# A change to a kernel

A Trainium2 kernel in raw Bass. Each change is traced through the code before it is run; then its result is given, and at the end why.

## The inputs

From the reference program:

~~~python
kernel_name = 'mk_gnn_resnorm_d2_gnn_r8_3d297f'
~~~

The reference program's inputs, by name, type and shape:

~~~text
x: float32 [6250, 256]
src: int32 [100000]
dst: int32 [100000]
L0_gnn_Wq: float32 [256, 256]
L0_gnn_Wk: float32 [256, 256]
L0_gnn_Wv: float32 [256, 256]
L0_gnn_ln_g: float32 [256]
L0_gnn_ln_b: float32 [256]
L0_gnn_W1: float32 [256, 1024]
L0_gnn_b1: float32 [1024]
L0_gnn_prelu_alpha: float32 [1024]
L0_gnn_W2: float32 [1024, 256]
L0_gnn_b2: float32 [256]
L1_gnn_W: float32 [256, 256]
L1_gnn_b: float32 [256]
~~~

## The kernel

This version passes the check below. Parts that the changes do not touch are left out, as marked.

~~~python
from contextlib import ExitStack
import concourse.bass as bass
from concourse import mybir
ALU = mybir.AluOpType
ACT = mybir.ActivationFunctionType
AX = mybir.AxisListType
F32 = mybir.dt.float32
BF16 = mybir.dt.bfloat16
I32 = mybir.dt.int32
P = 128
N_NODES, F, HEADS = 6250, 256, 8
DH = F // HEADS
N_EDGES = 100000
HID = 4 * F
HC = HID // P
FC = F // P
BIG = 1.0e30
EPS = 1e-5
WINS = -(-N_NODES // P)
WINS_PAD = WINS + 1
NODES_PAD = WINS_PAD * P
NO_NODE = WINS * P
TILES = -(-N_EDGES // P)
TROWS = 112
TPR = -(-TILES // TROWS)
TILES_PAD = TROWS * TPR
CHUNKS = 16
GS = 4
RING = 4
LAP = GS * RING
SLOTS = -(-(TILES + WINS - 1) // (CHUNKS * GS)) * CHUNKS * GS
SLOTS_TAB = -(-SLOTS // P) * P
SC = SLOTS_TAB // P
LAPS = SLOTS // LAP
PER_CHUNK = SLOTS // CHUNKS
CPOS = PER_CHUNK * P
AW = F + HEADS + 1
assert SLOTS % LAP == 0 and SLOTS_TAB >= SLOTS + LAP and TILES_PAD >= TILES
def wait(eng, sem, value):
    if not isinstance(value, int) or value > 0:
        eng.wait_ge(sem, value)
# ... lines 42 to 46 left out
class Shared:
    def __init__(self, nc, life):
        self.nc, self.life = nc, life
    def sb(self, name, shape, dt, life):
        return life.enter_context(self.nc.sbuf_tensor(name, shape, dt))
    def ps(self, name, shape, dt, life):
        return life.enter_context(self.nc.psum_tensor(name, shape, dt))
    def sem(self, name):
        return self.life.enter_context(self.nc.semaphore(name))
def build(nc, x, xT, edges, wqkv, ln_g, ln_b, w1, b1, alpha, w2, b2, wT, bl, out):
    with ExitStack() as top:
# ... lines 58 to 60 left out
        e.k_rows = nc.dram_tensor("k_rows", (NODES_PAD, F), F32).ap()
        e.v_rows = nc.dram_tensor("v_rows", (NODES_PAD, F), F32).ap()
        e.x1_rows = nc.dram_tensor("x1_rows", (WINS * P, F), F32).ap()
        e.key_rows = nc.dram_tensor("key_rows", (SLOTS_TAB, P), F32).ap()
# ... lines 65 to 71 left out
        e.ident_f = e.sb("ident_f", [P, P], F32, top)
        e.ident_b = e.sb("ident_b", [P, P], BF16, top)
        e.eps_col = e.sb("eps_col", [P, 1], F32, top)
# ... lines 75 to 84 left out
        e.cnt_rec = e.sb("cnt_rec", [P, WINS], F32, top)
# ... lines 86 to 90 left out
        e.agg = e.sb("agg", [P, WINS_PAD * F], F32, top)
# ... lines 92 to 130 left out
        def _(sp):
            sp.dma_start(ed[:], e.edges.rearrange("(p t) c -> p t c", p=TROWS)).then_inc(ed_in, 16)
            sp.wait_ge(tab_d, 20)
            sp.dma_start(e.key_rows.rearrange("(c p) r -> p c r", p=P), key[:]).then_inc(key_out, 16)
            sp.wait_ge(key_out, 16)
# ... lines 136 to 173 left out
            def step(ins):
                done[0] += 1
                ins.then_inc(tab_d, 1)
                dve.wait_ge(tab_d, done[0])
# ... lines 178 to 250 left out
QB = 5
QLAPS = WINS_PAD // (2 * QB)
Q_SCALE = float(F) ** -0.5
def project(nc, e):
    assert WINS_PAD % (2 * QB) == 0 and Q_SCALE == 2.0 ** -4
    with ExitStack() as ctx:
# ... lines 257 to 276 left out
        def _(sp):
            def load(i, b):
                wait(sp, projected, (2 * i + b - 1) * QB)
                sp.dma_start(xt[:, b], xT_v[:, :, bass.ds((2 * i + b) * (QB * P), QB * P)]).then_inc(xt_in[b], 16)
            def store(i, b):
                sp.wait_ge(kv_copied, (2 * i + b + 1) * QB)
                sp.dma_start(k_v[:, bass.ds((2 * i + b) * QB, QB), :], kv_sb[:, b, :, 0:F]).then_inc(kv_stored[b], 16)
                sp.dma_start(v_v[:, bass.ds((2 * i + b) * QB, QB), :], kv_sb[:, b, :, F:2 * F]).then_inc(kv_stored[b], 16)
            def lap(i, last):
                for b in range(2):
                    store(i, b)
                    if not last:
                        load(i + 1, b)
            sp.dma_start(w_sb[:], e.wqkv.rearrange("(c p) n -> p c n", p=P)).then_inc(w_in, 16)
            load(0, 0)
            load(0, 1)
            laps(sp, lap, QLAPS)
            for b in range(2):
                sp.wait_ge(kv_stored[b], 32 * QLAPS)
        @block.tensor
        def _(pe):
            def lap(i, last):
                for b in range(2):
                    pe.wait_ge(xt_in[b], 16 * (i + 1))
                    for m in range(QB):
                        done = (2 * i + b) * QB + m
                        par = (b * QB + m) % 2
                        wait(pe, kv_copied, done - 1)
                        wait(pe, q_lo, done - 1)
                        for c in range(FC):
                            pe.matmul(ps_kv[:, par, :], xt[:, b, c, m * P:(m + 1) * P], w_sb[:, c, 0:2 * F],
                                      start=(c == 0), stop=(c == FC - 1))
                        for c in range(FC):
                            mm = pe.matmul(ps_q[:, par, 0:F], xt[:, b, c, m * P:(m + 1) * P], w_sb[:, c, 2 * F:],
                                           start=(c == 0), stop=(c == FC - 1))
                        mm.then_inc(projected, 1)
            pe.wait_ge(w_in, 16)
            laps(pe, lap, QLAPS)
        @block.scalar
        def _(act):
            def lap(i, last):
                for b in range(2):
                    wait(act, kv_stored[b], 32 * i)
                    for m in range(QB):
                        done = (2 * i + b) * QB + m
                        par = (b * QB + m) % 2
                        act.wait_ge(projected, done + 1)
                        act.activation(kv_sb[:, b, m, :], ps_kv[:, par, :], ACT.Copy).then_inc(kv_copied, 1)
                        act.activation(e.q_parts[:, bass.ds(done * (3 * F), F)], ps_q[:, par, 0:F], ACT.Copy,
                                       scale=Q_SCALE).then_inc(q_hi, 1)
            laps(act, lap, QLAPS)
        @block.vector
        def _(dve):
            def lap(i, last):
                for t in range(2 * QB):
                    done = 2 * QB * i + t
                    par = t % 2
                    at = done * (3 * F)
                    dve.wait_ge(q_hi, done + 1)
                    dve.scalar_tensor_tensor(q_rest[:, par], ps_q[:, par, 0:F], Q_SCALE,
                                             e.q_parts[:, bass.ds(at, F)], ALU.mult, ALU.subtract).then_inc(q_less_hi, 1)
                    dve.wait_ge(q_less_hi, done + 1)
                    dve.tensor_scalar(e.q_parts[:, bass.ds(at + F, F)], q_rest[:, par], 1.0, None,
                                      ALU.mult).then_inc(q_mid, 1)
                    dve.wait_ge(q_mid, done + 1)
                    dve.tensor_tensor(e.q_parts[:, bass.ds(at + 2 * F, F)], q_rest[:, par],
                                      e.q_parts[:, bass.ds(at + F, F)], ALU.subtract).then_inc(q_lo, 1)
            laps(dve, lap, QLAPS)
def edge_scores(nc, e):
    with ExitStack() as ctx:
# ... lines 347 to 363 left out
        def _(pool):
            def lap(i, last):
                for g in range(RING):
                    n = i * RING + g
                    pool.wait_ge(staged, n + 1)
                    wait(pool, multiplied, n - RING + 1)
                    pool.sem_inc(pool_turns, 1)
                    for j in range(GS):
                        pool.indirect_dma_start(out=k_buf[:, g, j, :], out_offset=None, in_=e.k_rows[:, :],
                                                in_offset=bass.IndirectOffsetOnAxis(ap=e.stage[:, g, j:j + 1], axis=0)
                                                ).then_inc(rows_in[g], 16)
            laps(pool, lap, LAPS)
        @block.scalar
        def _(act):
            def stage_group(i, g):
                act.activation(e.stage[:, g, :], e.src_idx[:, bass.ds(i * LAP + g * GS, GS)],
                               ACT.Copy).then_inc(staged, 1)
            def lap(i, last):
                for g in range(RING):
                    n = i * RING + g
                    act.wait_ge(hot_turned, n + 1)
                    wait(act, q_picked, n - 1)
                    act.activation(hot_t[:, g % 2], ps_hot[:, g % 2, 0:GS, :], ACT.Copy).then_inc(hot_t_copied, 1)
                    if g == 0:
                        wait(act, rows_in[RING - 1], 16 * GS * i)
                        stage_group(i, RING - 1)
                    elif not last:
                        act.wait_ge(rows_in[g - 1], 16 * GS * (i + 1))
                        stage_group(i + 1, g - 1)
            for g in range(RING - 1):
                stage_group(0, g)
            laps(act, lap, LAPS)
        @block.vector
        def _(dve):
            def make_hot(i, g):
                wait(dve, hot_turned, i * RING + g - RING + 1)
                for j in range(GS):
                    ins = dve.tensor_scalar(hot[:, g, j, :], e.iota_b[:],
                                            e.dst_loc[:, bass.ds(i * LAP + g * GS + j, 1)], None, ALU.is_equal)
                ins.then_inc(hot_made, 1)
            def lap(i, last):
                for g in range(RING):
                    n = i * RING + g
                    dve.wait_ge(rows_in[g], 16 * GS * (i + 1))
                    dve.wait_ge(q_picked, n + 1)
                    dve.tensor_tensor(prod[:, g % 2], k_buf[:, g], ps_q[:, g % 2], ALU.mult).then_inc(multiplied, 1)
                    if g < 2:
                        make_hot(i, g + 2)
                    elif not last:
                        make_hot(i + 1, g - 2)
                    dve.wait_ge(multiplied, n + 1)
                    dve.tensor_reduce(e.score[:, bass.ds(n * (GS * HEADS), GS * HEADS)],
                                      prod[:, g % 2].rearrange("p j (h d) -> p (j h) d", d=DH),
                                      AX.X, ALU.add).then_inc(scored, 1)
            make_hot(0, 0)
            make_hot(0, 1)
            laps(dve, lap, LAPS)
        @block.tensor
        def _(pe):
            win_regs = [pe.alloc_register(f"pick_at{j}") for j in range(GS)]
            def turn(i, g):
                n = i * RING + g
                pe.wait_ge(hot_made, n + 1)
                wait(pe, hot_t_copied, n - 1)
                for j in range(GS):
                    mm = pe.transpose(ps_hot[:, g % 2, j, :], hot[:, g, j, :], e.ident_b[:])
                mm.then_inc(hot_turned, 1)
            def lap(i, last):
                for g in range(RING):
                    n = i * RING + g
                    if g < RING - 1:
                        turn(i, g + 1)
                    elif not last:
                        turn(i + 1, 0)
                    pe.reg_load(win_regs, e.q_at[0:1, bass.ds(n * GS, GS)])
                    pe.wait_ge(hot_t_copied, n + 1)
                    wait(pe, multiplied, n - 1)
                    for j in range(GS):
                        at = pe.snap(win_regs[j], min_val=0, max_val=(WINS_PAD - 1) * 3 * F)
                        for part in range(3):
                            mm = pe.matmul(ps_q[:, g % 2, j, :], hot_t[:, g % 2, j, :],
                                           e.q_parts[:, bass.ds(at + part * F, F)],
                                           start=(part == 0), stop=(part == 2))
                    mm.then_inc(q_picked, 1)
            turn(0, 0)
            laps(pe, lap, LAPS)
def edge_softmax(nc, e):
    QUADS = PER_CHUNK // 4
    with ExitStack() as ctx:
        key = e.sb("key_t", [P, CPOS], F32, ctx)
        cut = e.sb("cut", [P, CPOS + 1], F32, ctx)
# ... lines 455 to 478 left out
        def _(sp):
            for h in range(HEADS):
                sp.dma_start(key[h * CHUNKS:(h + 1) * CHUNKS, :],
                             e.key_rows[0:SLOTS, :].rearrange("(c s) r -> c (s r)", c=CHUNKS)).then_inc(key_in, 16)
        @block.gpsimd
        def _(pool):
            for n in range(QUADS):
                pool.tensor_copy(packed[:, 4 * n:4 * n + 4], score_v[:, 4 * n:4 * n + 4]).then_inc(s_packed, 1)
        @block.tensor
        def _(pe):
            for n in range(QUADS):
                pe.wait_ge(s_packed, n + 1)
                if n >= 4:
                    pe.wait_ge(s_copied, n - 3)
                for j in range(4):
                    mm = pe.transpose(ps_t[:, n % 4, j, :], packed[:, 4 * n + j].rearrange("p h c -> p (h c)"),
                                      e.ident_f[:])
                mm.then_inc(s_turned, 1)
            pe.wait_ge(spread_made, 1)
            pe.matmul(ps_c[:, 0:4 * CHUNKS], e.head_eq[:], spread[:].rearrange("p a c -> p (a c)"),
                      start=True, stop=True).then_inc(spread_done, 1)
            pe.wait_ge(m_made, 1)
            pe.wait_ge(s_copied, QUADS)
            for n in range(QUADS):
                if n >= 4:
                    pe.wait_ge(m_taken, n - 3)
                for j in range(4):
                    mm = pe.transpose(ps_t[:, n % 4, j, :], score_t[:, (4 * n + j) * P:(4 * n + j + 1) * P],
                                      e.ident_f[:])
                mm.then_inc(m_turned, 1)
        @block.scalar
        def _(act):
            for n in range(QUADS):
                act.wait_ge(s_turned, n + 1)
                act.activation(score_t[:, 4 * n * P:4 * (n + 1) * P], ps_t[:, n % 4].rearrange("p j r -> p (j r)"),
                               ACT.Copy).then_inc(s_copied, 1)
            act.wait_ge(m_taken, QUADS)
            act.activation(e.score[:], e.score[:], ACT.Exp).then_inc(exp_done, 1)
        @block.vector
        def _(dve):
            done = [0]
            def step(ins):
                done[0] += 1
                ins.then_inc(chunk_d, 1)
                dve.wait_ge(chunk_d, done[0])
            dve.wait_ge(key_in, 16 * HEADS)
# ... lines 525 to 536 left out
            dve.tensor_tensor(spread[:], ends[:].unsqueeze(2).to_broadcast([P, 4, CHUNKS]),
                              e.chunk_sel[:].unsqueeze(1).to_broadcast([P, 4, CHUNKS]), ALU.mult).then_inc(spread_made, 1)
            dve.wait_ge(spread_done, 1)
            step(dve.tensor_copy(allc[:].rearrange("p a c -> p (a c)"), ps_c[:, 0:4 * CHUNKS]))
# ... lines 541 to 547 left out
            dve.tensor_tensor_scan(score_t[:, ::-1], cut[:, CPOS:0:-1], run[:, ::-1], edge_max[:, 1:2],
                                   ALU.add, ALU.max).then_inc(m_made, 1)
            for n in range(QUADS):
                dve.wait_ge(m_turned, n + 1)
                sv = score_v[:, 4 * n:4 * n + 4]
                dve.tensor_tensor(sv, sv, ps_t[:, n % 4].rearrange("p j (h c) -> p j h c", c=CHUNKS),
                                  ALU.subtract).then_inc(m_taken, 1)
def segment_sums(nc, e, what, rows, sums, width, sums_at):
    msg = what == "msg"
    with ExitStack() as ctx:
# ... lines 558 to 572 left out
        def _(pool):
            def lap(i, last):
                for g in range(RING):
                    n = i * RING + g
                    pool.wait_ge(staged, n + 1)
                    if msg:
                        wait(pool, weighed_made, n - RING + 1)
                    else:
                        wait(pool, summed, GS * (n - RING + 1))
                    pool.sem_inc(pool_turns, 1)
                    for j in range(GS):
                        pool.indirect_dma_start(out=r_buf[:, g, j, :], out_offset=None, in_=rows[:, :],
                                                in_offset=bass.IndirectOffsetOnAxis(ap=e.stage[:, g, j:j + 1], axis=0)
                                                ).then_inc(rows_in[g], 16)
            laps(pool, lap, LAPS)
        @block.scalar
        def _(act):
            def stage_group(i, g):
                act.activation(e.stage[:, g, :], e.src_idx[:, bass.ds(i * LAP + g * GS, GS)],
                               ACT.Copy).then_inc(staged, 1)
            def lap(i, last):
                for g in range(RING):
                    n = i * RING + g
                    if g == 0:
                        wait(act, rows_in[RING - 1], 16 * GS * i)
                        stage_group(i, RING - 1)
                    elif not last:
                        act.wait_ge(rows_in[g - 1], 16 * GS * (i + 1))
                        stage_group(i + 1, g - 1)
                    if msg:
                        wait(act, summed, GS * (n - 1))
                        act.activation(weighed[:, g % 2, :, F:F + HEADS],
                                       e.score[:, bass.ds(n * (GS * HEADS), GS * HEADS)].rearrange(
                                           "p (j h) -> p j h", h=HEADS), ACT.Copy).then_inc(exps_put, 1)
            for g in range(RING - 1):
                stage_group(0, g)
            laps(act, lap, LAPS)
        @block.vector
        def _(dve):
            at_regs = [dve.alloc_register(f"{what}_at{j}") for j in range(GS)]
            def make_hot(i, g, j):
                if j == 0:
                    wait(dve, summed, GS * (i * RING + g - 1))
                ins = dve.tensor_scalar(hot[:, g % 2, j, :], e.iota_f[:],
                                        e.dst_loc[:, bass.ds(i * LAP + g * GS + j, 1)], None, ALU.is_equal)
                ins.then_inc(hot_made, 1)
            def weigh(i, g):
                n = i * RING + g
                dve.wait_ge(rows_in[g], 16 * GS * (i + 1))
                wait(dve, summed, GS * (n - 1))
                dve.tensor_tensor(
                    weighed[:, g % 2, :, 0:F].rearrange("p j (h d) -> p j h d", d=DH),
                    r_buf[:, g].rearrange("p j (h d) -> p j h d", d=DH),
                    e.score[:, bass.ds(n * (GS * HEADS), GS * HEADS)].rearrange(
                        "p (j h) -> p j h", h=HEADS).unsqueeze(3).to_broadcast([P, GS, HEADS, DH]),
                    ALU.mult).then_inc(weighed_made, 1)
            def add(i, g, j):
                n = i * RING + g
                if j == 0:
                    dve.reg_load(at_regs, sums_at[0:1, bass.ds(n * GS, GS)])
                at = dve.snap(at_regs[j], min_val=0, max_val=(WINS_PAD - 1) * width)
                dve.wait_ge(summed, GS * n + j + 1)
                wait(dve, added, GS * n + j)
                dst = sums[:, bass.ds(at, width)]
                dve.tensor_tensor(dst, dst, ps_sum[:, g % 2, j, 0:width], ALU.add).then_inc(added, 1)
            def lap(i, last):
                for g in range(RING):
                    if msg:
                        weigh(i, g)
                    for j in range(GS):
                        if g < RING - 1:
                            make_hot(i, g + 1, j)
                        elif not last:
                            make_hot(i + 1, 0, j)
                        if g > 0:
                            add(i, g - 1, j)
                        elif not isinstance(i, int) or i > 0:
                            add(i - 1, RING - 1, j)
            dve.memset(sums[:], 0.0).then_inc(cleared, 1)
            if msg:
                dve.memset(weighed[:, :, :, AW - 1:AW], 1.0).then_inc(cleared, 1)
            dve.wait_ge(cleared, 2 if msg else 1)
            for j in range(GS):
                make_hot(0, 0, j)
            laps(dve, lap, LAPS)
            for j in range(GS):
                add(LAPS - 1, RING - 1, j)
        @block.tensor
        def _(pe):
            def lap(i, last):
                for g in range(RING):
                    n = i * RING + g
                    if msg:
                        pe.wait_ge(cleared, 2)
                        pe.wait_ge(exps_put, n + 1)
                        pe.wait_ge(weighed_made, n + 1)
                    else:
                        pe.wait_ge(rows_in[g], 16 * GS * (i + 1))
                    pe.wait_ge(hot_made, GS * (n + 1))
                    wait(pe, added, GS * (n - 1))
                    for j in range(GS):
                        data = weighed[:, g % 2, j, :] if msg else r_buf[:, g, j, :]
                        pe.matmul(ps_sum[:, g % 2, j, 0:width], hot[:, g % 2, j, :], data,
                                  start=True, stop=True).then_inc(summed, 1)
            laps(pe, lap, LAPS)
PAIRS = -(-WINS // 2)
NLAPS = (PAIRS - 1) // 2
assert 2 * NLAPS == PAIRS - 1 and WINS % 2 == 1
def pair_laps(eng, body):
    body(0, 0, 2)
    body(1, 1, 2)
    with eng.Fori(1, NLAPS) as i:
        body(2 * i, 0, 2)
        body(2 * i + 1, 1, 2)
    body(PAIRS - 1, 0, 1)
LN_STEPS = 7
def layer_norm(dve, step, dst, src, mv, stats, nw, settled, var_ready, std_ready, count):
    for w in range(nw):
        step(dve.bn_stats(stats[:, w, :], src[:, w, :]), w == nw - 1)
    dve.sem_inc(settled, 1)
    for w in range(nw):
        step(dve.bn_aggr(mv[:, w, 0:2], stats[:, w, :]), w == nw - 1)
    dve.sem_inc(var_ready, 1)
    dve.wait_ge(std_ready, count)
    step(dve.reciprocal(mv[:, 0:nw, 3:4], mv[:, 0:nw, 2:3]))
    for w in range(nw):
        step(dve.tensor_scalar(dst[:, w, :], src[:, w, :], mv[:, w, 0:1], mv[:, w, 3:4],
                               ALU.subtract, ALU.mult), w == nw - 1)
def root(act, mv, nw, eps_col, var_ready, std_ready, count):
    act.wait_ge(var_ready, count)
    act.activation(mv[:, 0:nw, 2:3], mv[:, 0:nw, 1:2], ACT.Sqrt, bias=eps_col).then_inc(std_ready, 1)
def node_ffn(nc, e):
    with ExitStack() as ctx:
        w1_sb = e.sb("w1_sb", [P, FC, HID], F32, ctx)
        w2_sb = e.sb("w2_sb", [P, HC, F], F32, ctx)
        cols = e.sb("cols", [P, 3, HC], F32, ctx)
        neg = e.sb("neg", [P, 2, HC], F32, ctx)
        rows = e.sb("rows", [P, 3, F], F32, ctx)
        x_in = e.sb("x_in", [P, 2, 2, F], F32, ctx)
        rst = e.sb("rst", [P, 2, 2, F], F32, ctx)
        rst_t = e.sb("rst_t", [P, 2, FC, 2 * P], F32, ctx)
        relu_p = e.sb("relu_p", [P, 4, 2 * P], F32, ctx)
        relu_n = e.sb("relu_n", [P, 4, 2 * P], F32, ctx)
        hid = e.sb("hid", [P, HC, 2 * P], F32, ctx)
        zr = e.sb("zr", [P, 2, HEADS], F32, ctx)
        t0 = e.sb("t0", [P, 2, F], F32, ctx)
        mv = e.sb("mv", [P, 2, 4], F32, ctx)
        stats = e.sb("stats", [P, 2, 6], F32, ctx)
        ps_tr = e.ps("ps_tr", [P, FC, 2 * P], F32, ctx)
        ps_h = e.ps("ps_h", [P, 4, 512], F32, ctx)
        ps_f = e.ps("ps_f", [P, 2, 512], F32, ctx)
        par_in = e.sem("par_in")
        x_ld = [e.sem("x_ld0"), e.sem("x_ld1")]
        vec_d = e.sem("vec_d")
        rst_made = e.sem("rst_made")
        rst_turned = e.sem("rst_turned")
        rst_copied = e.sem("rst_copied")
        hid_mm = e.sem("hid_mm")
        relu_d = e.sem("relu_d")
        hid_made = e.sem("hid_made")
        ffn_mm = e.sem("ffn_mm")
        x1_made = e.sem("x1_made")
        x1_out = e.sem("x1_out")
        neg_made = e.sem("neg_made")
        var_ready = e.sem("var_ready")
        settled = e.sem("settled")
        std_ready = e.sem("std_ready")
        block = ctx.enter_context(nc.Block())
# ... lines 741 to 744 left out
        def _(sp):
            sp.dma_start(w1_sb[:], e.w1.rearrange("(c p) n -> p c n", p=P)).then_inc(par_in, 16)
            sp.dma_start(w2_sb[:], e.w2.rearrange("(c p) n -> p c n", p=P)).then_inc(par_in, 16)
            for k, col in enumerate((e.b1, e.alpha)):
                sp.dma_start(cols[:, k, :], col).then_inc(par_in, 16)
            for k, row in enumerate((e.ln_g, e.ln_b, e.b2)):
                sp.dma_start(rows[:, k, :], row.to_broadcast([P, F])).then_inc(par_in, 16)
            def body(n, par, nw):
                wait(sp, x1_made, n - 1)
                sp.dma_start(x_in[:, par, 0:nw, :], x_v[:, bass.ds(2 * n, nw), :]).then_inc(x_ld[par], 16)
            pair_laps(sp, body)
        @block.gpsimd
        def _(pool):
            def body(n, par, nw):
                pool.wait_ge(x1_made, n + 1)
                pool.dma_start(x1_v[:, bass.ds(2 * n, nw), :], x1_s[:, bass.ds(2 * n, nw), :]).then_inc(x1_out, 16)
            pair_laps(pool, body)
            pool.wait_ge(x1_out, 16 * PAIRS)
        @block.vector
        def _(dve):
            done = [0]
            def pre(n, par, nw, step):
                a = e.acc[:, bass.ds(2 * n * AW, nw * AW)].rearrange("p (w a) -> p w a", a=AW)
                h = t0[:, 0:nw]
                step(dve.tensor_scalar(zr[:, 0:nw], a[:, :, F:F + HEADS], 0.5, None, ALU.max))
                step(dve.reciprocal(zr[:, 0:nw], zr[:, 0:nw]))
                step(dve.tensor_tensor(h.rearrange("p w (h d) -> p w h d", d=DH),
                                       a[:, :, 0:F].rearrange("p w (h d) -> p w h d", d=DH),
                                       zr[:, 0:nw].unsqueeze(3).to_broadcast([P, nw, HEADS, DH]), ALU.mult))
                dve.wait_ge(x_ld[par], 8 * (n - par) + 16)
                step(dve.tensor_tensor(h, h, x_in[:, par, 0:nw], ALU.add))
                layer_norm(dve, step, h, h, mv, stats, nw, settled, var_ready, std_ready, 3 * n + 1)
                step(dve.tensor_tensor(h, h, rows[:, 0:1, :].to_broadcast([P, nw, F]), ALU.mult))
                dve.tensor_tensor(rst[:, par, 0:nw], h, rows[:, 1:2, :].to_broadcast([P, nw, F]),
                                  ALU.add).then_inc(rst_made, 1)
            def prelu(n, par, nw):
                for hc in range(HC):
                    dve.wait_ge(relu_d, HC * n + hc + 1)
                    if hc == 0:
                        wait(dve, ffn_mm, n)
                    dve.scalar_tensor_tensor(hid[:, hc, 0:nw * P], relu_n[:, hc % 4, 0:nw * P], neg[:, 1, hc:hc + 1],
                                             relu_p[:, hc % 4, 0:nw * P], ALU.mult, ALU.add).then_inc(hid_made, 1)
            def post(n, par, nw, step):
                y = t0[:, 0:nw]
                dve.wait_ge(ffn_mm, n + 1)
                step(dve.tensor_tensor(y, ps_f[:, 0:nw, 0:F], rows[:, 2:3, :].to_broadcast([P, nw, F]), ALU.add))
                step(dve.tensor_tensor(y, y, rst[:, par, 0:nw], ALU.add))
                layer_norm(dve, step, y, y, mv, stats, nw, settled, var_ready, std_ready, 3 * n + 2)
                step(dve.tensor_tensor(y, y, rows[:, 0:1, :].to_broadcast([P, nw, F]), ALU.mult))
                step(dve.tensor_tensor(y, y, rows[:, 1:2, :].to_broadcast([P, nw, F]), ALU.add))
                step(dve.tensor_tensor(y, y, x_in[:, par, 0:nw], ALU.add))
                layer_norm(dve, step, x1_s[:, bass.ds(2 * n, nw), :], y, mv, stats, nw,
                           settled, var_ready, std_ready, 3 * n + 3)
                dve.sem_inc(x1_made, 1)
            def counted(base):
                k = [0]
                def step(ins, last=True):
                    k[0] += 1
                    ins.then_inc(vec_d, 1)
                    if last:
                        dve.wait_ge(vec_d, base + k[0])
                return step
            STEPS = (5 + LN_STEPS) + (5 + 2 * LN_STEPS)
            def body(n, par, nw):
                step = counted(1 + n * STEPS)
                pre(n, par, nw, step)
                prelu(n, par, nw)
                post(n, par, nw, step)
            dve.wait_ge(par_in, 16 * 7)
            dve.tensor_scalar(neg[:], cols[:, 0:2, :], -1.0, None, ALU.mult).then_inc(neg_made, 1)
            a = e.acc[:].rearrange("p (w a) -> p w a", a=AW)
            dve.tensor_scalar(e.cnt_rec[:].unsqueeze(2), a[:, 0:WINS, AW - 1:AW], 1.0, None, ALU.max).then_inc(vec_d, 1)
            dve.wait_ge(vec_d, 1)
            dve.reciprocal(e.cnt_rec[:], e.cnt_rec[:]).then_inc(neg_made, 1)
            dve.wait_ge(neg_made, 2)
            pair_laps(dve, body)
        @block.scalar
        def _(act):
            act.wait_ge(neg_made, 1)
            act.wait_ge(par_in, 16 * 7)
            def body(n, par, nw):
                root(act, mv, nw, e.eps_col[:], var_ready, std_ready, 3 * n + 1)
                act.wait_ge(rst_turned, n + 1)
                act.activation(rst_t[:, par, :, 0:nw * P], ps_tr[:, :, 0:nw * P], ACT.Copy).then_inc(rst_copied, 1)
                for hc in range(HC):
                    act.wait_ge(hid_mm, HC * n + hc + 1)
                    wait(act, hid_made, HC * n + hc - 3)
                    act.activation(relu_p[:, hc % 4, 0:nw * P], ps_h[:, hc % 4, 0:nw * P], ACT.Relu,
                                   bias=cols[:, 0, hc:hc + 1])
                    act.activation(relu_n[:, hc % 4, 0:nw * P], ps_h[:, hc % 4, 0:nw * P], ACT.Relu,
                                   bias=neg[:, 0, hc:hc + 1], scale=-1.0).then_inc(relu_d, 1)
                root(act, mv, nw, e.eps_col[:], var_ready, std_ready, 3 * n + 2)
                root(act, mv, nw, e.eps_col[:], var_ready, std_ready, 3 * n + 3)
            pair_laps(act, body)
        @block.tensor
        def _(pe):
            pe.wait_ge(par_in, 16 * 7)
            def body(n, par, nw):
                pe.wait_ge(rst_made, n + 1)
                for w in range(nw):
                    for c in range(FC):
                        mm = pe.transpose(ps_tr[:, c, w * P:(w + 1) * P], rst[:, par, w, c * P:(c + 1) * P],
                                          e.ident_f[:])
                mm.then_inc(rst_turned, 1)
                pe.wait_ge(rst_copied, n + 1)
                for hc in range(HC):
                    wait(pe, relu_d, HC * n + hc - 3)
                    for c in range(FC):
                        mm = pe.matmul(ps_h[:, hc % 4, 0:nw * P], w1_sb[:, c, hc * P:(hc + 1) * P],
                                       rst_t[:, par, c, 0:nw * P], start=(c == 0), stop=(c == FC - 1))
                    mm.then_inc(hid_mm, 1)
                wait(pe, x1_made, n)
                for hc in range(HC):
                    pe.wait_ge(hid_made, HC * n + hc + 1)
                    for w in range(nw):
                        mm = pe.matmul(ps_f[:, w, 0:F], hid[:, hc, w * P:(w + 1) * P], w2_sb[:, hc, :],
                                       start=(hc == 0), stop=(hc == HC - 1))
                mm.then_inc(ffn_mm, 1)
            pair_laps(pe, body)
def node_out(nc, e):
    with ExitStack() as ctx:
        wt_sb = e.sb("wt_sb", [P, FC, F], F32, ctx)
        bl_row = e.sb("bl_row", [P, 1, F], F32, ctx)
        mean = e.sb("mean", [P, 2, F], F32, ctx)
        mean_t = e.sb("mean_t", [P, FC, 2 * P], F32, ctx)
        y = e.sb("y", [P, 2, F], F32, ctx)
        res = e.sb("res", [P, 2, 2, F], F32, ctx)
        mv = e.sb("mv_o", [P, 2, 4], F32, ctx)
        stats = e.sb("stats_o", [P, 2, 6], F32, ctx)
        ps_tr = e.ps("ps_tro", [P, FC, 2 * P], F32, ctx)
        ps_y = e.ps("ps_y", [P, 2, 512], F32, ctx)
        par_in = e.sem("o_par_in")
        vec_d = e.sem("o_vec_d")
        mean_made = e.sem("mean_made")
        mean_turned = e.sem("mean_turned")
        mean_copied = e.sem("mean_copied")
        y_mm = e.sem("y_mm")
        var_ready = e.sem("o_var_ready")
        settled = e.sem("o_settled")
        std_ready = e.sem("o_std_ready")
        res_made = e.sem("res_made")
        res_out = [e.sem("res_out0"), e.sem("res_out1")]
        block = ctx.enter_context(nc.Block())
        x1_s = e.x1_all[:].rearrange("p (w f) -> p w f", f=F)
        full = (WINS - 1) * P
        out_v = e.out[0:full, :].rearrange("(w p) f -> p w f", p=P)
        @block.sync
        def _(sp):
            sp.dma_start(wt_sb[:], e.wT.rearrange("(c p) n -> p c n", p=P)).then_inc(par_in, 16)
            sp.dma_start(bl_row[:, 0, :], e.bl.to_broadcast([P, F])).then_inc(par_in, 16)
            def body(n, par, nw):
                sp.wait_ge(res_made, n + 1)
                if nw == 2:
                    sp.dma_start(out_v[:, bass.ds(2 * n, 2), :], res[:, par]).then_inc(res_out[par], 16)
                else:
                    rest = N_NODES - full
                    sp.dma_start(e.out[full:N_NODES, :], res[0:rest, par, 0, :]).then_inc(res_out[par], 16)
            pair_laps(sp, body)
            sp.wait_ge(res_out[0], 16 * (NLAPS + 1))
            sp.wait_ge(res_out[1], 16 * NLAPS)
        @block.vector
        def _(dve):
            STEPS = 2 + 7
            def body(n, par, nw):
                base = n * STEPS
                k = [0]
                def step(ins, last=True):
                    k[0] += 1
                    ins.then_inc(vec_d, 1)
                    if last:
                        dve.wait_ge(vec_d, base + k[0])
                for w in range(nw):
                    ins = dve.tensor_scalar(mean[:, w, :], e.agg[:, bass.ds((2 * n + w) * F, F)],
                                            e.cnt_rec[:, bass.ds(2 * n + w, 1)], None, ALU.mult)
                ins.then_inc(mean_made, 1)
                dve.wait_ge(y_mm, n + 1)
                step(dve.tensor_tensor(y[:, 0:nw], ps_y[:, 0:nw, 0:F], bl_row[:].to_broadcast([P, nw, F]), ALU.add))
                step(dve.scalar_tensor_tensor(y[:, 0:nw], y[:, 0:nw], 0.0, x1_s[:, bass.ds(2 * n, nw), :],
                                              ALU.max, ALU.add))
                wait(dve, res_out[par], 8 * (n - par))
                layer_norm(dve, step, res[:, par], y, mv, stats, nw, settled, var_ready, std_ready, n + 1)
                dve.sem_inc(res_made, 1)
            dve.wait_ge(par_in, 32)
            pair_laps(dve, body)
        @block.scalar
        def _(act):
            def body(n, par, nw):
                act.wait_ge(mean_turned, n + 1)
                act.activation(mean_t[:, :, 0:nw * P], ps_tr[:, :, 0:nw * P], ACT.Copy).then_inc(mean_copied, 1)
                root(act, mv, nw, e.eps_col[:], var_ready, std_ready, n + 1)
            pair_laps(act, body)
        @block.tensor
        def _(pe):
            pe.wait_ge(par_in, 32)
            def body(n, par, nw):
                pe.wait_ge(mean_made, n + 1)
                for w in range(nw):
                    for c in range(FC):
                        mm = pe.transpose(ps_tr[:, c, w * P:(w + 1) * P], mean[:, w, c * P:(c + 1) * P], e.ident_f[:])
                mm.then_inc(mean_turned, 1)
                pe.wait_ge(mean_copied, n + 1)
                for w in range(nw):
                    for c in range(FC):
                        mm = pe.matmul(ps_y[:, w, 0:F], mean_t[:, c, w * P:(w + 1) * P], wt_sb[:, c, :],
                                       start=(c == 0), stop=(c == FC - 1))
                mm.then_inc(y_mm, 1)
            pair_laps(pe, body)
_INS = ["x", "xT", "edges", "wqkv", "ln_g", "ln_b", "w1", "b1", "alpha", "w2", "b2", "wT", "bl"]
def kernel(**inputs):
    import numpy as _np
    import concourse.bacc as _bacc
    from concourse.bass_utils import run_bass_kernel_spmd as _run
    g = {k: _np.asarray(v) for k, v in inputs.items()}
# ... lines 958 to 981 left out
    args = [nc.dram_tensor(f"in_{k}", arrays[f"in_{k}"].shape, mybir.dt.from_np(arrays[f"in_{k}"].dtype),
                           kind="ExternalInput").ap() for k in _INS]
    args.append(nc.dram_tensor("out_0", (N_NODES, F), F32, kind="ExternalOutput").ap())
# ... lines 985 to 988 left out
~~~

## The check

Each version is built for the chip and then run in the instruction-level simulator with its race detector on. The run must end, and the outputs must be finite and agree with the reference within bounds. A version can fail by a data race, a semaphore race, a deadlock, NaN or inf, wrong values, a read of memory that it has not written, or a refusal by the build. The simulator fills memory that was never written with NaN and refuses most reads of bytes that still belong to an earlier tile.

## Change 1, to the kernel above

~~~diff
--- before.py
+++ after.py
@@ -679,12 +679,14 @@
 NLAPS = (PAIRS - 1) // 2
 assert 2 * NLAPS == PAIRS - 1 and WINS % 2 == 1
 def pair_laps(eng, body):
-    body(0, 0, 2)
-    body(1, 1, 2)
-    with eng.Fori(1, NLAPS) as i:
-        body(2 * i, 0, 2)
-        body(2 * i + 1, 1, 2)
-    body(PAIRS - 1, 0, 1)
+    body(0, 0, 2, 2)
+    body(1, 1, 2, 2)
+    with eng.Fori(1, NLAPS - 1) as i:
+        body(2 * i, 0, 2, 2)
+        body(2 * i + 1, 1, 2, 2)
+    body(PAIRS - 3, 0, 2, 2)
+    body(PAIRS - 2, 1, 2, 1)
+    body(PAIRS - 1, 0, 1, 0)
 LN_STEPS = 7
 def layer_norm(dve, step, dst, src, mv, stats, nw, settled, var_ready, std_ready, count):
     for w in range(nw):
@@ -711,8 +713,8 @@
         x_in = e.sb("x_in", [P, 2, 2, F], F32, ctx)
         rst = e.sb("rst", [P, 2, 2, F], F32, ctx)
         rst_t = e.sb("rst_t", [P, 2, FC, 2 * P], F32, ctx)
-        relu_p = e.sb("relu_p", [P, 4, 2 * P], F32, ctx)
-        relu_n = e.sb("relu_n", [P, 4, 2 * P], F32, ctx)
+        relu_p = e.sb("relu_p", [P, HC, 2 * P], F32, ctx)
+        relu_n = e.sb("relu_n", [P, HC, 2 * P], F32, ctx)
         hid = e.sb("hid", [P, HC, 2 * P], F32, ctx)
         zr = e.sb("zr", [P, 2, HEADS], F32, ctx)
         t0 = e.sb("t0", [P, 2, F], F32, ctx)
@@ -731,6 +733,7 @@
         relu_d = e.sem("relu_d")
         hid_made = e.sem("hid_made")
         ffn_mm = e.sem("ffn_mm")
+        ffn_read = e.sem("ffn_read")
         x1_made = e.sem("x1_made")
         x1_out = e.sem("x1_out")
         neg_made = e.sem("neg_made")
@@ -749,13 +752,13 @@
                 sp.dma_start(cols[:, k, :], col).then_inc(par_in, 16)
             for k, row in enumerate((e.ln_g, e.ln_b, e.b2)):
                 sp.dma_start(rows[:, k, :], row.to_broadcast([P, F])).then_inc(par_in, 16)
-            def body(n, par, nw):
+            def body(n, par, nw, nxt):
                 wait(sp, x1_made, n - 1)
                 sp.dma_start(x_in[:, par, 0:nw, :], x_v[:, bass.ds(2 * n, nw), :]).then_inc(x_ld[par], 16)
             pair_laps(sp, body)
         @block.gpsimd
         def _(pool):
-            def body(n, par, nw):
+            def body(n, par, nw, nxt):
                 pool.wait_ge(x1_made, n + 1)
                 pool.dma_start(x1_v[:, bass.ds(2 * n, nw), :], x1_s[:, bass.ds(2 * n, nw), :]).then_inc(x1_out, 16)
             pair_laps(pool, body)
@@ -764,6 +767,7 @@
         def _(dve):
             done = [0]
             def pre(n, par, nw, step):
+                root_no = 3 * n - 1 if not isinstance(n, int) or n > 0 else 1
                 a = e.acc[:, bass.ds(2 * n * AW, nw * AW)].rearrange("p (w a) -> p w a", a=AW)
                 h = t0[:, 0:nw]
                 step(dve.tensor_scalar(zr[:, 0:nw], a[:, :, F:F + HEADS], 0.5, None, ALU.max))
@@ -773,28 +777,30 @@
                                        zr[:, 0:nw].unsqueeze(3).to_broadcast([P, nw, HEADS, DH]), ALU.mult))
                 dve.wait_ge(x_ld[par], 8 * (n - par) + 16)
                 step(dve.tensor_tensor(h, h, x_in[:, par, 0:nw], ALU.add))
-                layer_norm(dve, step, h, h, mv, stats, nw, settled, var_ready, std_ready, 3 * n + 1)
+                layer_norm(dve, step, h, h, mv, stats, nw, settled, var_ready, std_ready, root_no)
                 step(dve.tensor_tensor(h, h, rows[:, 0:1, :].to_broadcast([P, nw, F]), ALU.mult))
-                dve.tensor_tensor(rst[:, par, 0:nw], h, rows[:, 1:2, :].to_broadcast([P, nw, F]),
-                                  ALU.add).then_inc(rst_made, 1)
-            def prelu(n, par, nw):
+                step(dve.tensor_tensor(rst[:, par, 0:nw], h, rows[:, 1:2, :].to_broadcast([P, nw, F]), ALU.add))
+                dve.sem_inc(rst_made, 1)
+            def prelu(n, nw):
+                wait(dve, ffn_mm, n)
                 for hc in range(HC):
                     dve.wait_ge(relu_d, HC * n + hc + 1)
-                    if hc == 0:
-                        wait(dve, ffn_mm, n)
-                    dve.scalar_tensor_tensor(hid[:, hc, 0:nw * P], relu_n[:, hc % 4, 0:nw * P], neg[:, 1, hc:hc + 1],
-                                             relu_p[:, hc % 4, 0:nw * P], ALU.mult, ALU.add).then_inc(hid_made, 1)
+                    dve.scalar_tensor_tensor(hid[:, hc, 0:nw * P], relu_n[:, hc, 0:nw * P], neg[:, 1, hc:hc + 1],
+                                             relu_p[:, hc, 0:nw * P], ALU.mult, ALU.add).then_inc(hid_made, 1)
             def post(n, par, nw, step):
                 y = t0[:, 0:nw]
                 dve.wait_ge(ffn_mm, n + 1)
-                step(dve.tensor_tensor(y, ps_f[:, 0:nw, 0:F], rows[:, 2:3, :].to_broadcast([P, nw, F]), ALU.add))
+                dve.tensor_tensor(y, ps_f[:, 0:nw, 0:F], rows[:, 2:3, :].to_broadcast([P, nw, F]),
+                                  ALU.add).then_inc(ffn_read, 1)
+                dve.wait_ge(ffn_read, n + 1)
                 step(dve.tensor_tensor(y, y, rst[:, par, 0:nw], ALU.add))
-                layer_norm(dve, step, y, y, mv, stats, nw, settled, var_ready, std_ready, 3 * n + 2)
+                first = 3 * n + 3 if nw == 2 else 3 * n + 2
+                layer_norm(dve, step, y, y, mv, stats, nw, settled, var_ready, std_ready, first)
                 step(dve.tensor_tensor(y, y, rows[:, 0:1, :].to_broadcast([P, nw, F]), ALU.mult))
                 step(dve.tensor_tensor(y, y, rows[:, 1:2, :].to_broadcast([P, nw, F]), ALU.add))
                 step(dve.tensor_tensor(y, y, x_in[:, par, 0:nw], ALU.add))
                 layer_norm(dve, step, x1_s[:, bass.ds(2 * n, nw), :], y, mv, stats, nw,
-                           settled, var_ready, std_ready, 3 * n + 3)
+                           settled, var_ready, std_ready, first + 1)
                 dve.sem_inc(x1_made, 1)
             def counted(base):
                 k = [0]
@@ -804,12 +810,15 @@
                     if last:
                         dve.wait_ge(vec_d, base + k[0])
                 return step
-            STEPS = (5 + LN_STEPS) + (5 + 2 * LN_STEPS)
-            def body(n, par, nw):
-                step = counted(1 + n * STEPS)
-                pre(n, par, nw, step)
-                prelu(n, par, nw)
-                post(n, par, nw, step)
+            PRE = 6 + LN_STEPS
+            POST = 4 + 2 * LN_STEPS
+            FEWER = 3
+            def body(n, par, nw, nxt):
+                if not isinstance(n, int) or n > 0:
+                    post(n - 1, 1 - par, 2, counted(1 + (n + 1) * PRE + (n - 1) * POST - (0 if nxt else FEWER)))
+                prelu(n, nw)
+                if nxt:
+                    pre(n + 1, 1 - par, nxt, counted(1 + (n + 1) * PRE + n * POST))
             dve.wait_ge(par_in, 16 * 7)
             dve.tensor_scalar(neg[:], cols[:, 0:2, :], -1.0, None, ALU.mult).then_inc(neg_made, 1)
             a = e.acc[:].rearrange("p (w a) -> p w a", a=AW)
@@ -817,35 +826,55 @@
             dve.wait_ge(vec_d, 1)
             dve.reciprocal(e.cnt_rec[:], e.cnt_rec[:]).then_inc(neg_made, 1)
             dve.wait_ge(neg_made, 2)
+            pre(0, 0, 2, counted(1))
             pair_laps(dve, body)
+            post(PAIRS - 1, 0, 1, counted(1 + PAIRS * PRE - FEWER + (PAIRS - 1) * POST))
         @block.scalar
         def _(act):
             act.wait_ge(neg_made, 1)
             act.wait_ge(par_in, 16 * 7)
-            def body(n, par, nw):
-                root(act, mv, nw, e.eps_col[:], var_ready, std_ready, 3 * n + 1)
+            def relus(n, nw, chunks):
+                for hc in chunks:
+                    act.wait_ge(hid_mm, HC * n + hc + 1)
+                    if hc == 0:
+                        wait(act, hid_made, HC * n)
+                    act.activation(relu_p[:, hc, 0:nw * P], ps_h[:, hc % 4, 0:nw * P], ACT.Relu,
+                                   bias=cols[:, 0, hc:hc + 1])
+                    act.activation(relu_n[:, hc, 0:nw * P], ps_h[:, hc % 4, 0:nw * P], ACT.Relu,
+                                   bias=neg[:, 0, hc:hc + 1], scale=-1.0).then_inc(relu_d, 1)
+            def copy_turned(n, par, nw):
                 act.wait_ge(rst_turned, n + 1)
                 act.activation(rst_t[:, par, :, 0:nw * P], ps_tr[:, :, 0:nw * P], ACT.Copy).then_inc(rst_copied, 1)
-                for hc in range(HC):
-                    act.wait_ge(hid_mm, HC * n + hc + 1)
-                    wait(act, hid_made, HC * n + hc - 3)
-                    act.activation(relu_p[:, hc % 4, 0:nw * P], ps_h[:, hc % 4, 0:nw * P], ACT.Relu,
-                                   bias=cols[:, 0, hc:hc + 1])
-                    act.activation(relu_n[:, hc % 4, 0:nw * P], ps_h[:, hc % 4, 0:nw * P], ACT.Relu,
-                                   bias=neg[:, 0, hc:hc + 1], scale=-1.0).then_inc(relu_d, 1)
-                root(act, mv, nw, e.eps_col[:], var_ready, std_ready, 3 * n + 2)
-                root(act, mv, nw, e.eps_col[:], var_ready, std_ready, 3 * n + 3)
+            def take_root(nw, count):
+                root(act, mv, nw, e.eps_col[:], var_ready, std_ready, count)
+            def body(n, par, nw, nxt):
+                later = not isinstance(n, int) or n > 0
+                relus(n, nw, range(0, 3))
+                if later:
+                    take_root(2, 3 * n)
+                relus(n, nw, range(3, 6))
+                if later:
+                    take_root(2, 3 * n + 1)
+                relus(n, nw, range(6, HC))
+                if nxt:
+                    take_root(nxt, 3 * n + 2)
+                    copy_turned(n + 1, 1 - par, nxt)
+            take_root(2, 1)
+            copy_turned(0, 0, 2)
             pair_laps(act, body)
+            take_root(1, 3 * PAIRS - 1)
+            take_root(1, 3 * PAIRS)
         @block.tensor
         def _(pe):
             pe.wait_ge(par_in, 16 * 7)
-            def body(n, par, nw):
+            def turn(n, par, nw):
                 pe.wait_ge(rst_made, n + 1)
                 for w in range(nw):
                     for c in range(FC):
                         mm = pe.transpose(ps_tr[:, c, w * P:(w + 1) * P], rst[:, par, w, c * P:(c + 1) * P],
                                           e.ident_f[:])
                 mm.then_inc(rst_turned, 1)
+            def body(n, par, nw, nxt):
                 pe.wait_ge(rst_copied, n + 1)
                 for hc in range(HC):
                     wait(pe, relu_d, HC * n + hc - 3)
@@ -853,32 +882,36 @@
                         mm = pe.matmul(ps_h[:, hc % 4, 0:nw * P], w1_sb[:, c, hc * P:(hc + 1) * P],
                                        rst_t[:, par, c, 0:nw * P], start=(c == 0), stop=(c == FC - 1))
                     mm.then_inc(hid_mm, 1)
-                wait(pe, x1_made, n)
+                wait(pe, ffn_read, n)
                 for hc in range(HC):
                     pe.wait_ge(hid_made, HC * n + hc + 1)
                     for w in range(nw):
                         mm = pe.matmul(ps_f[:, w, 0:F], hid[:, hc, w * P:(w + 1) * P], w2_sb[:, hc, :],
                                        start=(hc == 0), stop=(hc == HC - 1))
                 mm.then_inc(ffn_mm, 1)
+                if nxt:
+                    turn(n + 1, 1 - par, nxt)
+            turn(0, 0, 2)
             pair_laps(pe, body)
 def node_out(nc, e):
     with ExitStack() as ctx:
         wt_sb = e.sb("wt_sb", [P, FC, F], F32, ctx)
         bl_row = e.sb("bl_row", [P, 1, F], F32, ctx)
-        mean = e.sb("mean", [P, 2, F], F32, ctx)
-        mean_t = e.sb("mean_t", [P, FC, 2 * P], F32, ctx)
+        mean = e.sb("mean", [P, 2, 2, F], F32, ctx)
+        mean_t = e.sb("mean_t", [P, 2, FC, 2 * P], F32, ctx)
         y = e.sb("y", [P, 2, F], F32, ctx)
         res = e.sb("res", [P, 2, 2, F], F32, ctx)
         mv = e.sb("mv_o", [P, 2, 4], F32, ctx)
         stats = e.sb("stats_o", [P, 2, 6], F32, ctx)
-        ps_tr = e.ps("ps_tro", [P, FC, 2 * P], F32, ctx)
-        ps_y = e.ps("ps_y", [P, 2, 512], F32, ctx)
+        ps_tr = e.ps("ps_tro", [P, 2, FC, 2 * P], F32, ctx)
+        ps_y = e.ps("ps_y", [P, 2, 2, 512], F32, ctx)
         par_in = e.sem("o_par_in")
         vec_d = e.sem("o_vec_d")
         mean_made = e.sem("mean_made")
         mean_turned = e.sem("mean_turned")
         mean_copied = e.sem("mean_copied")
         y_mm = e.sem("y_mm")
+        y_read = e.sem("y_read")
         var_ready = e.sem("o_var_ready")
         settled = e.sem("o_settled")
         std_ready = e.sem("o_std_ready")
@@ -892,7 +925,7 @@
         def _(sp):
             sp.dma_start(wt_sb[:], e.wT.rearrange("(c p) n -> p c n", p=P)).then_inc(par_in, 16)
             sp.dma_start(bl_row[:, 0, :], e.bl.to_broadcast([P, F])).then_inc(par_in, 16)
-            def body(n, par, nw):
+            def body(n, par, nw, nxt):
                 sp.wait_ge(res_made, n + 1)
                 if nw == 2:
                     sp.dma_start(out_v[:, bass.ds(2 * n, 2), :], res[:, par]).then_inc(res_out[par], 16)
@@ -904,50 +937,69 @@
             sp.wait_ge(res_out[1], 16 * NLAPS)
         @block.vector
         def _(dve):
-            STEPS = 2 + 7
-            def body(n, par, nw):
-                base = n * STEPS
+            STEPS = 1 + LN_STEPS
+            def take_mean(n, par, nw):
+                wait(dve, mean_turned, n - 1)
+                for w in range(nw):
+                    ins = dve.tensor_scalar(mean[:, par, w, :], e.agg[:, bass.ds((2 * n + w) * F, F)],
+                                            e.cnt_rec[:, bass.ds(2 * n + w, 1)], None, ALU.mult)
+                ins.then_inc(mean_made, 1)
+            def body(n, par, nw, nxt):
                 k = [0]
                 def step(ins, last=True):
                     k[0] += 1
                     ins.then_inc(vec_d, 1)
                     if last:
-                        dve.wait_ge(vec_d, base + k[0])
-                for w in range(nw):
-                    ins = dve.tensor_scalar(mean[:, w, :], e.agg[:, bass.ds((2 * n + w) * F, F)],
-                                            e.cnt_rec[:, bass.ds(2 * n + w, 1)], None, ALU.mult)
-                ins.then_inc(mean_made, 1)
+                        dve.wait_ge(vec_d, n * STEPS + k[0])
+                if nxt:
+                    take_mean(n + 1, 1 - par, nxt)
                 dve.wait_ge(y_mm, n + 1)
-                step(dve.tensor_tensor(y[:, 0:nw], ps_y[:, 0:nw, 0:F], bl_row[:].to_broadcast([P, nw, F]), ALU.add))
+                dve.tensor_tensor(y[:, 0:nw], ps_y[:, par, 0:nw, 0:F], bl_row[:].to_broadcast([P, nw, F]),
+                                  ALU.add).then_inc(y_read, 1)
+                dve.wait_ge(y_read, n + 1)
                 step(dve.scalar_tensor_tensor(y[:, 0:nw], y[:, 0:nw], 0.0, x1_s[:, bass.ds(2 * n, nw), :],
                                               ALU.max, ALU.add))
                 wait(dve, res_out[par], 8 * (n - par))
                 layer_norm(dve, step, res[:, par], y, mv, stats, nw, settled, var_ready, std_ready, n + 1)
                 dve.sem_inc(res_made, 1)
             dve.wait_ge(par_in, 32)
+            take_mean(0, 0, 2)
             pair_laps(dve, body)
         @block.scalar
         def _(act):
-            def body(n, par, nw):
+            def copy_turned(n, par, nw):
                 act.wait_ge(mean_turned, n + 1)
-                act.activation(mean_t[:, :, 0:nw * P], ps_tr[:, :, 0:nw * P], ACT.Copy).then_inc(mean_copied, 1)
+                wait(act, y_mm, n - 1)
+                act.activation(mean_t[:, par, :, 0:nw * P], ps_tr[:, par, :, 0:nw * P],
+                               ACT.Copy).then_inc(mean_copied, 1)
+            def body(n, par, nw, nxt):
+                if nxt:
+                    copy_turned(n + 1, 1 - par, nxt)
                 root(act, mv, nw, e.eps_col[:], var_ready, std_ready, n + 1)
+            copy_turned(0, 0, 2)
             pair_laps(act, body)
         @block.tensor
         def _(pe):
             pe.wait_ge(par_in, 32)
-            def body(n, par, nw):
+            def turn(n, par, nw):
                 pe.wait_ge(mean_made, n + 1)
+                wait(pe, mean_copied, n - 1)
                 for w in range(nw):
                     for c in range(FC):
-                        mm = pe.transpose(ps_tr[:, c, w * P:(w + 1) * P], mean[:, w, c * P:(c + 1) * P], e.ident_f[:])
+                        mm = pe.transpose(ps_tr[:, par, c, w * P:(w + 1) * P], mean[:, par, w, c * P:(c + 1) * P],
+                                          e.ident_f[:])
                 mm.then_inc(mean_turned, 1)
+            def body(n, par, nw, nxt):
+                if nxt:
+                    turn(n + 1, 1 - par, nxt)
                 pe.wait_ge(mean_copied, n + 1)
+                wait(pe, y_read, n - 1)
                 for w in range(nw):
                     for c in range(FC):
-                        mm = pe.matmul(ps_y[:, w, 0:F], mean_t[:, c, w * P:(w + 1) * P], wt_sb[:, c, :],
+                        mm = pe.matmul(ps_y[:, par, w, 0:F], mean_t[:, par, c, w * P:(w + 1) * P], wt_sb[:, c, :],
                                        start=(c == 0), stop=(c == FC - 1))
                 mm.then_inc(y_mm, 1)
+            turn(0, 0, 2)
             pair_laps(pe, body)
 _INS = ["x", "xT", "edges", "wqkv", "ln_g", "ln_b", "w1", "b1", "alpha", "w2", "b2", "wT", "bl"]
 def kernel(**inputs):
~~~

### Trace

1. Inventory, in diff order.
 - `pair_laps`: peels two more bodies and adds an argument `nxt`.
 - `relu_p`, `relu_n`: 4 slots become HC = 8.
 - New semaphore `ffn_read`; SP and Pool bodies only gain `nxt`.
 - DVE in `node_ffn`: `pre(n+1)` and `post(n-1)` move around `prelu(n)`. Root counts, `PRE`, `POST`, `FEWER` and vec_d bases are new, and the `rst` write becomes a step.
 - ACT: relus in three groups with roots between, and the copy of `ps_tr` one pair ahead.
 - PE: `turn(n+1)` at the end of the body; `ps_f` gated by `ffn_read`.
 - `node_out`: `mean`, `mean_t`, `ps_tro`, `ps_y` doubled by parity; new `y_read`; `STEPS` = 8; mean, turn and copy run one pair ahead.

2. Loop cover. WINS = 49, PAIRS = 25, NLAPS = 12. The old `Fori(1, NLAPS)` followed by pair 24 covers 2..23, so the end is exclusive. The new loop has i = 1..10, pairs 2..21, then 22 (par 0), 23 (par 1, nxt 1), 24 (par 0, nw 1, nxt 0). Every pair occurs once with its own parity.

3. Do the vec_d bases match? `layer_norm` makes 3·nw+1 steps: 7 or 4. `pre` makes 4, then 7, then 2 = 13 = `PRE`; for nw = 1, 10. `post` makes 1+7+3+7 = 18 = `POST`, its first add now counting on `ffn_read`.
 - The `cnt_rec` step gives 1; `pre(0)` base 1 ends at 14; `pre(1)` base 14 ends at 27.
 - `post(0)` base 1+26 = 27 ends at 45; `pre(2)` base 1+26+18 = 45.
 - Pair 24: `pre(24)` has 10 steps, so `post(23)` starts at 1+25·13+23·18−3; the final `post(24)` adds one POST. Every base equals the running count.

4. Do the root counts match on both engines? DVE order is pre0, pre1, post0, post0, pre2, post1, post1: 1, 2, 3, 4, 5, 6, 7. `root_no` = 3n−1 gives 2, 5, and 71 for pair 24; `first` = 3n+3 gives 3, 6, and 72 for pair 23. Pair 24 uses 3·24+2 = 74, then 75. ACT takes 1; body n takes 3n, 3n+1 and 3n+2; the tail takes 3·25−1 = 74 and 75. The nw arguments agree too: `take_root(nxt, 71)` in body 23 has nw 1, and 72 and 73 have nw 2. The sequences coincide.

5. Can `node_ffn` lock up? In body n, PE needs `rst_copied` n+1, made by ACT at the end of body n−1. For hc = 4, PE needs `relu_d` 8n+1, and ACT's first group gives 8n+3. ACT then waits for root 3n; DVE's `post(n-1)` needs `ffn_mm` n, done in PE body n−1. After root 3n+1 ACT runs chunks 6 and 7; its only `hid_made` wait is 8n at hc = 0, from `prelu(n-1)`. DVE then runs `prelu(n)`, PE the second matmul, DVE `pre(n+1)`, whose root 3n+2 ACT reaches after its relus. Finally PE turns and ACT copies. In pair 24 no turn or copy remains, and the last post needs `ffn_mm` 25. The chain always advances.

6. Does the x load now come too late for the earlier pre? `pre(n+1)` waits for load n+1; SP issues it once `x1_made` is n. `post(n-1)` reaches that value before `pre(n+1)` in the same DVE body. Loads 0 and 1 need nothing. Thresholds 8(n−par)+16 are 16, 16, 32, matching one increment of 16 per load of that parity. The overwritten slot belonged to pair n−1, whose last read was a waited step before `dve.sem_inc(x1_made, 1)`. That order holds.

7. `relu_p`/`relu_n` and `hid`. ACT's write at hc = 0 of pair n waits `hid_made` 8n, so all eight slots of pair n−1 were read; ACT is strict FIFO as the Trainium skill's PSUM page states, and `relu_d` on the second activation covers the first. DVE writes `hid` after `ffn_mm` n. `ps_h` has four 2 KiB banks; PE's `relu_d` 8n+hc−3 is exactly the chunk four before. No overlap found.

8. `ps_f` lost its `x1_made` wait. Its only reader is the add that carries `.then_inc(ffn_read, 1)`. PE waits `ffn_read` n before pair n's first write, so reads 0..n−1 are finished. Was anything else protected? `rst_t` and `rst` alternate: `pre(n+1)` overwrites the `rst` of pair n−1 after `post(n-1)`'s waited read and after `ffn_mm` n, whose matmuls follow that turn; the Trainium skill's TensorE page says matmuls complete in program order. ACT overwrites `rst_t` of pair n−1 only after it consumed all of that pair's `hid_mm`. `ps_tr` is turned for n+1 after PE waited `rst_copied` n+1.

9. `t0`, `mv`, `stats`, `zr` are single. Is `t0` rewritten while the `rst` add still reads it? `post(n)` starts after `prelu(n+1)`'s predecessor `pre(n+1)`, and that add is now a `step` with a wait. `mv` column 2 is read only after `std_ready`, and the next `bn_aggr` follows a waited step. `post` reads `y` after its own `ffn_read` wait. No same-engine read is left bare.

10. `node_out` slots. `take_mean(n+1)` waits `mean_turned` n: turn n−1 is finished. `turn(n+1)` waits `mean_copied` n; `copy_turned(n+1)` waits `y_mm` n; the matmul for n waits `y_read` n−1, so the read of pair n−2 is done. Pairs 0 and 1 skip these on fresh slots.
 - Each `ps_tro` parity is 2·256·4 = 2048 B, one bank; `ps_y` is four banks; 6 of 8. In `node_ffn` the sum stays 1+4+2 = 7. Concurrent engines meet different banks: for example DVE reads `ps_y[1-par]` while PE writes `ps_y[par]`.

11. `node_out` progress and counts. DVE makes mean n+1 first, PE turns it, then multiplies pair n, whose copy came one body earlier; ACT copies n+1, then roots pair n. Root needs `y_mm` n+1 through DVE, which PE issues without needing the root. Steps are 1+7 = 8; pair 24 starts at 192. The `res` wait 8(n−par) is 16 at n = 2, the first store of that parity.

12. Correction to step 9's wording: `post(n)` opens body n+1, ahead of `prelu(n+1)`, directly after `pre(n+1)`. The waited step is then all the more what orders `t0`, and the conclusion stands.

13. Space and operands. SBUF grows by 8 KiB per partition in `node_ffn` and 6 KiB in `node_out`; the totals depend on allocations in the omitted lines of `build`, where `acc` and `x1_all` are set up, so no sum is formed. The omitted `laps` is not touched. Operands keep their engines and dtypes; the only new DVE PSUM reads have one PSUM input. If `x1_all` shared bytes with `acc`, `post(n)` would still write behind the windows already read by `pre(n+1)`.

14. Weighing. No fault is found in counts, order, banks or slots. The riskiest new access is PE rewriting `ps_f` after the add in `post` of the previous pair has read it; `wait(pe, ffn_read, n)` orders the two. The remaining doubt is the unseen SBUF total. The forecast is a pass.

Verdict before the run: it passes the check (chance of passing: 88 in 100).

### Result

The version passed the check.

## Why change 1 passed

A near version deadlocked:

~~~text
DeadlockException: Deadlock detected!
simulate(): machine quiescent with 27 timeline(s) still parked — deadlock:
  core 0 I-4541: parked on SemWait { wait: SyncWait { sync_type: semaphore, id: 164, ant_name: Some("x1_made"), wait_mode: sem_ge_imm, wait_value: Some(24), wait_reg: None }, receive_overhead_ns: 8 }
  core 0 I-5295: parked on SemWait { wait: SyncWait { sync_type: semaphore, id: 155, ant_name: Some("vec_d"), wait_mode: sem_ge_imm, wait_value: Some(741), wait_reg: None }, receive_overhead_ns: 7 }
[cut]
~~~

From that version to this one:

~~~diff
--- before.py
+++ after.py
@@ -813,7 +813,8 @@
             PRE = 6 + LN_STEPS
             POST = 4 + 2 * LN_STEPS
+            FEWER = 3
             def body(n, par, nw, nxt):
                 if not isinstance(n, int) or n > 0:
-                    post(n - 1, 1 - par, 2, counted(1 + (n + 1) * PRE + (n - 1) * POST))
+                    post(n - 1, 1 - par, 2, counted(1 + (n + 1) * PRE + (n - 1) * POST - (0 if nxt else FEWER)))
                 prelu(n, nw)
                 if nxt:
@@ -828,5 +829,5 @@
             pre(0, 0, 2, counted(1))
             pair_laps(dve, body)
-            post(PAIRS - 1, 0, 1, counted(1 + PAIRS * PRE - 2 - 1 + (PAIRS - 1) * POST))
+            post(PAIRS - 1, 0, 1, counted(1 + PAIRS * PRE - FEWER + (PAIRS - 1) * POST))
         @block.scalar
         def _(act):
~~~

The easiest place to break was the absolute `vec_d` count at the only pair with one window. `layer_norm` makes 3·nw+1 steps, so `pre` makes 13 for two windows and 10 for `pre(24)`. In the pipelined order `pre(24)` runs before `post(23)`, so `post(23)` must start from 1 + 24·13 + 10 + 23·18 = 737. The line that keeps this is the base in `body`, with `- (0 if nxt else FEWER)`: in pair 24 `nxt` is 0 and the base is 1 + 25·13 + 23·18 − 3 = 737.

The near version lacked that term, so its base was 740. The first counted step of `post(23)` raised `vec_d` to 738 and then waited for 741. The message shows exactly that: `vec_d` with `wait_value: Some(741)`. The other printed wait, `x1_made` at 24, is met only by the `dve.sem_inc(x1_made, 1)` at the end of `post(23)`, so it follows from the first.

The last `post` base was already right there: `- 2 - 1` equals `- FEWER`, so that edit changes no value.

The deciding rule comes from the code: a wait for more increments than were issued before it on the same queue, with no other source, never ends. The message confirms it.

On a chip. No chip run of this version is shown, and a pass in the simulator leaves that open.

The trace in hindsight. The forecast was right. Step 3 decided it: it counted 10 steps for `pre(24)` and placed `post(23)` at "1+25·13+23·18−3", which is the 737 that the near version missed by three.

Step 13 is false in "6 KiB in `node_out`": `mean` and `mean_t` each grow from 2 KiB to 4 KiB per partition, so the growth is 4 KiB. The 8 KiB for `node_ffn` is right.

Step 13 also rests on left-out lines of `build` for the total and for whether `x1_all` shares bytes with `acc`. The build's acceptance settles the space doubt, though the layout stays unseen. Step 14 ranked `ps_f` as riskiest; its closing line holds, but the near version broke at the `vec_d` base.

To carry over. When a software pipeline moves one item's early stage ahead of the previous item's late stage, recount every absolute semaphore base at a short last item, because its smaller step count now comes before the previous item's waits.
